# A change to a kernel

A Trainium2 kernel in raw Bass. Each change is traced through the code before it is run; then its result is given, and at the end why.

## The inputs

From the reference program:

~~~python
kernel_name = 'mk_xattn_ffn_d2_seqx_r8_27bf2f'
~~~

The reference program's inputs, by name, type and shape:

~~~text
x: float32 [4, 256, 128]
ctx_1024: float32 [4, 256, 128]
L0_xattn_Wq: float32 [128, 128]
L0_xattn_bq: float32 [128]
L0_xattn_Wk: float32 [128, 128]
L0_xattn_bk: float32 [128]
L0_xattn_Wv: float32 [128, 128]
L0_xattn_bv: float32 [128]
L0_xattn_Wo: float32 [128, 128]
L0_xattn_bo: float32 [128]
L0_ffn_gate_w1: float32 [128, 128]
L0_ffn_gate_b1: float32 [128]
L0_ffn_gate_w2: float32 [8, 128]
L0_ffn_gate_b2: float32 [8]
L0_ffn_W1: float32 [512, 128]
L0_ffn_b1: float32 [512]
L0_ffn_W2: float32 [128, 512]
L0_ffn_b2: float32 [128]
L0_ffn_TW1: float32 [8, 512, 128]
L0_ffn_Tb1: float32 [8, 512]
L0_ffn_TW2: float32 [8, 128, 512]
L0_ffn_Tb2: float32 [8, 128]
L1_xattn_wq_w: float32 [128, 1024]
L1_xattn_wq_b: float32 [1024]
L1_xattn_wk_w: float32 [128, 1024]
L1_xattn_wk_b: float32 [1024]
L1_xattn_wv_w: float32 [128, 1024]
L1_xattn_wv_b: float32 [1024]
L1_xattn_mk: float32 [1, 128, 1024]
L1_xattn_mv: float32 [1, 128, 1024]
L1_xattn_wo_w: float32 [1024, 128]
L1_xattn_wo_b: float32 [128]
L1_ffn_Wr: float32 [128, 8]
L1_ffn_router_bias: float32 [8]
L1_ffn_Wg: float32 [4, 128, 64]
L1_ffn_Wu: float32 [4, 128, 64]
L1_ffn_Wd: float32 [4, 64, 128]
L1_ffn_conv_w: float32 [4, 1, 128]
L1_ffn_conv_b: float32 [128]
~~~

## The kernel

This version passes the check below. Parts that the changes do not touch are left out, as marked.

~~~python
from contextlib import ExitStack
import numpy as np
import concourse.bass as bass
from concourse import mybir
F32 = mybir.dt.float32
BF16 = mybir.dt.bfloat16
ALU = mybir.AluOpType
ACT = mybir.ActivationFunctionType
AX = mybir.AxisListType
P = 128
B, S, D = 4, 256, 128
T = B * S
NT = T // P
TB = S // P
H = 16
DK0 = D // H
DK1 = 64
MEM = 128
KT1 = (S + MEM) // P
E, F = 8, 512
J = P // E
FC = F // P
EM, EI = 4, 64
KC = 4
EPS = 1e-5
BF16_ONES = float(np.array(0x3F803F80, np.uint32).view(np.float32))
CUBIC = 0.044715
SETS = 4
ROWS0 = P // SETS
PACK = {}
def _pack(name, *widths):
    at = 0
    for key, w in widths:
        PACK[key] = (name, at, w)
        at += w
    return at
N_EARLY = _pack("early", ("wk0", D), ("wv0", D), ("wq0", D), ("ident", P), ("bk0", 1), ("bq0", 1),
                ("gb1", 1), ("gb2", 1), ("b1", FC), ("bq1", H // 2), ("bk1", H // 2), ("convw", KC))
N_LATE = _pack("late", ("wo0", D), ("pick", 2 * 32), ("gw1", D), ("gw2", P),
               ("delta", J), ("w1", F), ("w2", FC * D), ("tb1", F), ("tb2", D), ("wgu", 2 * EM * EI),
               ("wd", 2 * D), ("wr", E), ("before", E * E))
ROWS = {}
# ... lines 43 to 46 left out
N_ROWS = _at
def in_group(b, c):
    return c < (H // 2, H // 2, H // 2 - 2, H // 4)[b]
def scaled(b, c):
    return sum(in_group(e, 2 * i) for e in range(B) for i in range(H // 4) if (e, i) <= (b, c // 2))
def schedule():
    units = []
    ring = [0]
    def small(kind, key, readers, banks):
        units.append((kind, key, (banks[ring[0] % len(banks)],), readers))
        ring[0] += 1
    def double(kind, key, readers, banks):
        ring[0] += ring[0] % 2
        at = ring[0] % len(banks)
        units.append((kind, key, banks[at:at + 2], readers))
        ring[0] += 2
    def two(kind, key, readers, banks):
        at = ring[0] % len(banks)
        units.append((kind, key, (banks[at], banks[(at + 1) % len(banks)]), readers))
        ring[0] += 2
    def step(kind, key, engines="v"):
        units.append((kind, key, (), engines))
    fillers = [0]
    def warm(n):
        for _ in range(n):
            units.append(("warm", (fillers[0],), (everything[ring[0] % 8],), "-"))
            fillers[0] += 1
        ring[0] += 1
    def place(todo, banks):
        for kind, key, readers in todo:
            if readers in ("", "A"):
                step(kind, key, "a" if readers else "v")
            elif kind == "a1":
                double(kind, key, readers, banks)
            else:
                small(kind, key, readers, banks)
    everything, wide, narrow0, narrow1 = tuple(range(8)), (0, 1, 2, 3, 4, 5), (4, 5, 6, 7), (0, 1, 7)
    step("moments", (0, 0))
    step("norm", (0, 0))
    for b in range(1, B):
        step("moments", (0, b))
    warm(3)
    for i in range(2):
        small("k0", (0, i), "a", everything)
    small("xt0", (0,), "a", everything)
    warm(2)
    for i in range(2):
        small("q0", (0, i), "v", everything)
    two("a0", (0, 0), "v", everything)
    step("norm", (0, 1))
    for u in range(1, 3):
        two("a0", (0, u), "v", everything)
    small("k0", (1, 0), "a", everything)
    warm(2)
    small("xt0", (1,), "a", everything)
    two("a0", (0, 3), "v", everything)
    small("q0", (1, 0), "a", everything)
    warm(2)
    small("t0", (0, 0), "v", everything)
    warm(1)
    def scores(b, g):
        for u in (2 * g, 2 * g + 1):
            at = 2 * (u % 2)
            units.append(("s0", (b, u), (at, at + 1), "a"))
    dense = {
        (0, 0): [("v0", (0,), "v"), ("k0", (1, 1), "a")],
        (0, 1): [("q0", (1, 1), "a"), ("t0", (0, 1), "v"), ("norm", (0, 2), "")],
        (0, 2): [("k0", (2, 0), "a"), ("v0", (1,), "v"), ("xt0", (2,), "a"), ("norm", (0, 3), "")],
        (0, 3): [("q0", (2, 0), "a"), ("t0", (1, 2), "v")],
        (1, 0): [("k0", (2, 1), "a"), ("v1", (4, 0), "v")],
        (1, 1): [("q0", (2, 1), "a"), ("v1", (4, 1), "v"), ("w0", (0,), "v"), ("moments", (1, 0), "")],
        (1, 2): [("k0", (3, 0), "a"), ("v1", (5, 0), "v"), ("xt0", (3,), "a"), ("norm", (1, 0), "")],
        (1, 3): [("q0", (3, 0), "a"), ("xt1", (0,), "a"), ("t0", (2, 2), "v")],
        (2, 0): [("g1", (0,), "a"), ("k0", (3, 1), "a"), ("v1", (5, 1), "v")],
        (2, 1): [("q0", (3, 1), "a"), ("v1", (6, 0), "v"), ("w0", (1,), "v"), ("moments", (1, 1), "")],
        (2, 2): [("v1", (6, 1), "v"), ("norm", (1, 1), ""), ("v1", (7, 0), "v")],
        (2, 3): [("v1", (7, 1), "v"), ("xt1", (1,), "a"), ("t0", (3, 2), "v")],
        (3, 0): [("g1", (1,), "a"), ("k1", (0, 0), "a"), ("v1", (0, 0), "v")],
        (3, 1): [("k1", (0, 1), "a"), ("v1", (0, 1), "v"), ("w0", (2,), "v"), ("moments", (1, 2), "")],
        (3, 2): [("k1", (0, 2), "a"), ("v1", (1, 0), "v"), ("norm", (1, 2), "")],
        (3, 3): [("xt1", (2,), "a"), ("k1", (0, 3), "a"), ("v1", (1, 1), "v")],
    }
    tops_due = [(b, u) for b in range(B) for u in range(8)][4:]
    for n in range(B * SETS):
        b, g = divmod(n, SETS)
        ahead = 3 if b == 0 else 2
        due, tops_due = tops_due[:ahead], tops_due[ahead:]
        for key in due[:-1]:
            two("a0", key, "v", narrow0)
        scores(b, g)
        for key in due[-1:]:
            two("a0", key, "v", narrow0)
        place(dense[b, g], narrow0)
        if g:
            small("o0", (b, g - 1), "a", narrow0)
        if g == SETS - 1:
            small("o0", (b, g), "a", narrow0)
        if g == 0 and b:
            small("d0", (b - 1,), "v", narrow0)
    small("g1", (B - 2,), "a", wide)
    small("v1", (2, 0), "v", wide)
    small("d0", (B - 1,), "v", wide)
    for c in range(4, 6):
        small("k1", (0, c), "a", wide)
    small("v1", (2, 1), "v", wide)
    small("w0", (B - 1,), "v", wide)
    step("moments", (1, B - 1))
    for c in range(6, H // 2):
        small("k1", (0, c), "a", wide)
    step("norm", (1, B - 1))
    small("k1", (1, 0), "a", wide)
    warm(2)
    small("xt1", (B - 1,), "a", wide)
    for c in range(1, 3):
        small("k1", (1, c), "a", wide)
    small("g1", (B - 1,), "a", wide)
    small("k1", (1, 3), "a", wide)
    small("gc", (), "v", wide)
    small("v1", (3, 0), "v", wide)
    small("mb", (), "v", wide)
    for k in range(4):
        small("m1", (k,), "v", wide)
    def u1(b):
        for c in range(2):
            small("u1", (b, c), "a", wide)
# ... lines 172 to 218 left out
    def at_slot(n, *work):
        finishing.setdefault(n, []).extend(work)
    def gate_up(t):
        return ("gu", (t,), "av"), ("swish", (t,), "")
# ... lines 223 to 247 left out
    def after(n):
        b, c = divmod(n, pairs)
        banks = ((6, 1)[c % 2] if b == B - 1 else 6,)
        if in_group(b, c):
            units.append(("o1", (b, c), banks, "a"))
        else:
            units.append(("o1", (b, c), banks, ""))
            step("head_out", (b, c))
# ... lines 256 to 294 left out
def xattn_ffn_kernel(nc, x, ctx_t, early, late, rows, tw1, tw2, wq1, wk1, wv1, wo1, mem_k, mem_v, out):
    units = schedule()
    index, count, read_count, when_read = {}, {}, {}, {}
    last_of_bank, before = {}, []
    for kind, key, banks, readers in units:
        count[kind] = count.get(kind, 0) + 1
        index[kind, key] = (count[kind], banks)
        before.append([last_of_bank.get(k) for k in banks])
# ... lines 303 to 313 left out
    with ExitStack() as ctx:
        def sb(name, shape, dt=F32):
            return ctx.enter_context(nc.sbuf_tensor(name, shape, dt))
        sems = {}
        def sem(name):
            if name not in sems:
                sems[name] = ctx.enter_context(nc.semaphore(name))
            return sems[name]
        psum = ctx.enter_context(nc.psum_tensor("psum", [P, 8, 512], F32))
# ... lines 323 to 327 left out
        r_w = sb("r_w", [P, 6144])
# ... lines 329 to 334 left out
        q0_sb, k0_sb = (r_k[:, i * 4096:(i + 1) * 4096].rearrange("p (b g s) -> p b g s", b=B, g=SETS)
                        for i in range(2))
# ... lines 337 to 351 left out
        mem_v_sb = r_p[:, 4 * KT1 * S:4 * KT1 * S + H * DK1]
        v0 = r_v[:, 0:NT * H * 32].rearrange("p (t h e) -> p t h e", t=NT, h=H)
        v1 = r_v[:, :].rearrange("p (t n) -> p t n", t=NT)
        conv = r_q[:, 6144:6144 + T]
        router = r_q[:, 7168:7168 + 4 * NT * E].rearrange("p (n t e) -> p n t e", n=4, t=NT)
        margin, ties = (r_q[:, 7424 + i * TB * E * E:7424 + (i + 1) * TB * E * E].rearrange(
            "p (t i j) -> p t i j", t=TB, i=E) for i in range(2))
        ctx_sb = sb("ctx_sb", [P, T])
        early_sb = sb("early_sb", [P, N_EARLY])
        late_sb = sb("late_sb", [P, N_LATE])
        rows_sb = sb("rows_sb", [P, N_ROWS])
        def pk(key, p=P):
            name, at, w = PACK[key]
            return (early_sb if name == "early" else late_sb)[0:p, at:at + w]
# ... lines 366 to 368 left out
        xn = sb("xn", [P, NT, D])
        xt = sb("xt", [P, T])
        stats = sb("stats", [P, NT, 6])
        mv = sb("mv", [P, NT, 2])
# ... lines 373 to 376 left out
        nm0 = sb("nm0", [P, 3, TB, P])
        bias0 = sb("bias0", [P, SETS, 2])
        ident_bf = sb("ident_bf", [P, P], BF16)
        nm_part1 = sb("nm_part1", [P, TB, 2, DK1], BF16)
        nmt1 = sb("nmt1", [P, 2, S], BF16)
        pick_sum = sb("pick_sum", [P, 2, pairs])
        rden1 = sb("rden1", [P, 2, S])
        rden0 = rden1[:, 0, :]
        ones64 = sb("ones64", [P, DK1])
        hsum = sb("hsum", [P, B])
        gate_relu = rden1[:, 1, :]
        gcol = sb("gcol", [P, B])
        gwide = sb("gwide", [P, B, P])
        gdiag = sb("gdiag", [P, B, J])
        mb1 = sb("mb1", [P, FC, B])
        mb1_root = sb("mb1_root", [P, FC, B])
        key_sum = late_sb[:, PACK["w1"][1]:PACK["w1"][1] + 4 * S].rearrange("p (n j s) -> p n j s", n=2, j=2)
        spare_w = [r_w[:, 4608 + i * 256:4864 + i * 256] for i in range(6)]
        hid, hidt, gu_t = spare_w[0:2], spare_w[2:4], spare_w[4:6]
        gu_w = [late_sb[:, PACK["tb1"][1] + i * 256:PACK["tb1"][1] + (i + 1) * 256] for i in range(2)]
        rank = sb("rank", [P, NT, E])
        half_bias = sb("half_bias", [P, E])
        xt_last = r_v[:, 0:S + 4]
        taps = [r_v[:, 512 + k * P:512 + (k + 1) * P] for k in range(KC)]
        cw_sum = sb("cw_sum", [P, 2, NT])
        stay = sb("stay", [P, NT])
        sums_c, inverse_c = sb("sums_c", [P, 32]), sb("inverse_c", [P, 32])
        inverse_rows = nc.dram_tensor("inverse_rows", [2, 2048], F32).ap()
        def row(key):
            at, w = ROWS[key]
            return rows_sb[:, at:at + w]
        ident = pk("ident")
        def o1_columns(b, c):
            first, second = slice(0, S), slice(S, 2 * S)
            return (second, first) if in_group(b, c) else (first, second)
        def nm_buffer(b, part):
            return 2 if (b, part) == (0, 1) else b % 2
        def ready(eng, kind, *key):
            n, banks = index[kind, key]
            eng.wait_ge(sem(kind + "_filled"), n)
            return (banks or index["cv", key][1])[0]
        def bank(n, cols=slice(0, 512), parts_=slice(0, P)):
            return psum[parts_, n, cols]
# ... lines 420 to 423 left out
        def _(sp):
            sp.dma_start(xs[0][:, 0:TB, :], x_tiles[:, 0:TB, :]).then_inc(sem("x_first_loaded"), 16)
            sp.dma_start(early_sb[:, :], early).then_inc(sem("early_loaded"), 16)
            sp.dma_start(ctx_sb[:, 0:S], ctx_t[:, 0:S]).then_inc(sem("ctx_first_loaded"), 16)
            sp.wait_ge(sem("bias0_cleared"), 1)
            at = PACK["bk0"][1]
            biases = early[:, at:at + 2].rearrange("(g j d) n -> j d g n", j=SETS, d=DK0)
            at = PACK["ident"][1]
            for j in range(SETS):
                rows_ = ROWS0 * j
                sp.dma_start(bias0[rows_:rows_ + DK0, :, :], biases[j]).then_inc(sem("bias0_loaded"), 16)
                sp.dma_start(bias0[rows_ + DK0:rows_ + DK0 + SETS, :, :].rearrange("p g n -> p (g n)"),
                             early[0:2 * SETS:2, at:at + 2 * SETS]).then_inc(sem("bias0_loaded"), 16)
            sp.dma_start(xs[0][:, TB:NT, :], x_tiles[:, TB:NT, :]).then_inc(sem("x_loaded"), 16)
            sp.dma_start(ctx_sb[:, S:T], ctx_t[:, S:T]).then_inc(sem("ctx_loaded"), 16)
            sp.dma_start(rows_sb[:, :], rows.broadcast_to([P, N_ROWS])).then_inc(sem("rows_loaded"), 16)
            sp.dma_start(late_sb[:, :], late).then_inc(sem("late_loaded"), 16)
            sp.dma_start(wv1_sb, wv1).then_inc(sem("wv1_loaded"), 16)
            half = tw_sb[0].shape[1] // 2
            for i, w in enumerate((tw1, tw2)):
                for j in range(2):
                    sp.dma_start(tw_sb[i][:, j * half:(j + 1) * half], w[:, j * half:(j + 1) * half]).then_inc(
                        sem("tw_loaded"), 16)
                if i == 0:
                    sp.dma_start(wk1_sb, wk1).then_inc(sem("wk1_loaded"), 16)
            sp.dma_start(wq1_sb, wq1).then_inc(sem("wq1_loaded"), 16)
            sp.dma_start(wo1_sb, wo1).then_inc(sem("wo1_loaded"), 16)
            for i in range(2):
                sp.wait_ge(sem("s0_filled"), (B - 1 + i) * 8)
                for j in range(2):
                    sp.dma_start(kb[i][j * DK1:(j + 1) * DK1, :, S:keys], mem_k[:, j::2, :]).then_inc(
                        sem("mem_k_loaded"), 16)
            sp.wait_ge(sem("y1_filled"), B)
            sp.dma_start(mem_v_sb, mem_v).then_inc(sem("memv_loaded"), 16)
            for b in range(B):
                if b == 0:
                    sp.wait_ge(sem("sums_c_cleared"), 1)
                group = sum(in_group(b, c) for c in range(pairs))
                sp.wait_ge(sem("o1_read_a"), when_read["o1", (b, group - 1), "a"])
                blocks, cols = group * S // 32, slice(0, group * S)
                for j in range(2):
                    sp.dma_start(sums_c[j * DK1:j * DK1 + blocks, :],
                                 sums1[j * DK1:j * DK1 + 1, cols].rearrange("p (n x) -> p n x", x=32)).then_inc(
                                     sem("sums1_gathered"), 16)
                sp.wait_ge(sem("inverse1_ready"), b + 1)
                sp.dma_start(inverse_rows.rearrange("j (n x) -> (j n) x", x=32), inverse_c[:, :]).then_inc(
                    sem("inverse1_written"), 16)
                sp.wait_ge(sem("inverse1_written"), 16 * (b + 1))
                if b:
# ... lines 473 to 482 left out
        def _(pe):
            def matmul(o, w, m, start=True, stop=True):
                return nc.tensor.matmul(o, w, m, start=start, stop=stop, skip_group_check=True)
            def k0(o, b, i):
                if b == 0:
                    pe.wait_ge(sem("ctx_first_loaded"), 16)
                    pe.wait_ge(sem("pads_filled"), 1)
                elif b == 1:
                    pe.wait_ge(sem("ctx_loaded"), 16)
                for j in range(2):
                    mm = matmul(bank(o, slice(j * S, (j + 1) * S)), pad_k[:, 2 * i + j, :],
                                ctx_sb[:, b * S:(b + 1) * S])
                return mm
            def v0_(o, half):
                for t in range(4):
                    at = half * 512 + t * P
                    mm = matmul(bank(o, slice(t * P, (t + 1) * P)), ctx_sb[:, at:at + P], pk("wv0"))
                return mm
            def transposes(layer, o, b):
                pe.wait_ge(sem("xn_ready"), layer * B + b + 1)
                for t in range(TB):
                    mm = nc.tensor.transpose(bank(o, slice(t * P, (t + 1) * P)), xn[:, b * TB + t, :], ident)
                return mm
            def q0(o, b, i):
                pe.wait_ge(sem("xt0_read_a"), b + 1)
                if b == 0:
                    pe.wait_ge(sem("pads_filled"), 2)
                for j in range(2):
                    mm = matmul(bank(o, slice(j * S, (j + 1) * S)), pad_q[:, 2 * i + j, :], xt[:, b * S:(b + 1) * S])
                return mm
            def tops(ap):
                return ap.bitcast(BF16)[:, 1::2]
            def row_group(u, j):
                at = ROWS0 * (2 * (u % 2) + j)
                return u // 2, slice(at, at + ROWS0)
            def a0(o, b, u):
                for kind in ("q0", "k0"):
                    who = "v" if kind == "q0" and b == 0 else "a"
                    pe.wait_ge(sem(f"{kind}_read_{who}"), when_read[kind, (b, u // 4), who])
                for qt in range(TB):
                    for j in range(2):
                        g, rows_ = row_group(u, j)
                        mm = matmul(bank(index["a0", (b, u)][1][j], slice(qt * S, (qt + 1) * S)),
                                    tops(q0_sb[rows_, b, g, qt * P:(qt + 1) * P]), tops(k0_sb[rows_, b, g, :]))
                return mm
            def t0(o, b, part):
                pe.wait_ge(sem("a0_read_v"), 16 * b + (16 if part else 8))
                for qt in range(TB):
                    mm = nc.tensor.transpose(bank(o, slice(qt * P, (qt + 1) * P)), nm0[:, nm_buffer(b, part), qt, :],
                                             ident)
                return mm
            def s0(o, b, u):
                pe.wait_ge(sem("t0_read_v"), b + 2 if b or u >= 4 else 1)
                for kt in range(TB):
                    for j in range(2):
                        g, rows_ = row_group(u, j)
                        mm = matmul(bank(o + j, slice(kt * S, (kt + 1) * S)), k0_sb[rows_, b, g, kt * P:(kt + 1) * P],
                                    q0_sb[rows_, b, g, :])
                return mm
            def o0(o, b, g):
                if b % 2 == 0 and g == 0:
                    pe.wait_ge(sem("v0_read_v"), b // 2 + 1)
                pe.wait_ge(sem("s0_read_a"), 8 * b + 2 * g + 2)
                for kt in range(TB):
                    for j in range(4):
                        pair = 8 * b + 2 * g + j // 2
                        mm = matmul(bank(o, slice(0, S), slice(32 * j, 32 * j + 32)),
                                    v0[:, b * TB + kt, 4 * g + j, :], p0[:, pair % 4, j % 2, kt, :],
                                    start=(kt == 0), stop=(kt == TB - 1))
                return mm
            def d0(o, b):
                if b == 0:
                    pe.wait_ge(sem("late_loaded"), 16)
                pe.wait_ge(sem("o0_read_a"), 4 * b + 4)
                for i in range(2):
                    for g in range(4):
                        mm = matmul(bank(o, slice(i * S, (i + 1) * S), slice(32 * g, 32 * g + 32)),
                                    pk("pick")[:, i * 32:(i + 1) * 32], u0[b % 2][:, g * S:(g + 1) * S])
                return mm
            def w0(o, b):
                pe.wait_ge(sem("d0_read_v"), b + 1)
                for t in range(TB):
                    mm = matmul(bank(o, slice(t * P, (t + 1) * P)), heads0[b % 2][:, t * P:(t + 1) * P], pk("wo0"))
                return mm
            def v1_(o, t, half):
                pe.wait_ge(sem("wv1_loaded"), 16)
                return matmul(bank(o), ctx_sb[:, t * P:(t + 1) * P], wv1_sb[:, half * 512:(half + 1) * 512])
            def k1(o, b, c):
                pe.wait_ge(sem("wk1_loaded"), 16)
                return matmul(bank(o, slice(0, S)), wk1_sb[:, c * P:(c + 1) * P], ctx_sb[:, b * S:(b + 1) * S])
            def g1(o, b):
                pe.wait_ge(sem("xt1_read_a"), b + 1)
                return matmul(bank(o, slice(0, S)), pk("gw1"), xt[:, b * S:(b + 1) * S])
            def gc(o):
                pe.wait_ge(sem("g1_read_a"), B)
                return matmul(bank(o, slice(0, B)), pk("gw2"), hsum[:, :])
            def mb(o):
                pe.wait_ge(sem("gc_read_v"), 1)
                for c in range(FC):
                    mm = matmul(bank(o, slice(c * B, (c + 1) * B)), pk("tb1")[:, c * P:(c + 1) * P], gcol[:, :])
                return mm
            def merge(i, o, k):
                if i == 0 and k == 0:
                    pe.wait_ge(sem("tw_loaded"), 4 * 16)
                    pe.wait_ge(sem("gdiag_ready"), 1)
                for n in range(8):
                    at = (k * 8 + n) * P if i == 0 else (n * FC + k) * P
                    mm = matmul(bank(o, slice(n * B * J, (n + 1) * B * J)), tw_sb[i][:, at:at + P],
                                gdiag[:, :, :].rearrange("p b j -> p (b j)"))
                return mm
            def u1(o, b, c2):
                if b == 0 and c2 == 0:
                    pe.wait_ge(sem("m1_read_v"), 4)
                for j in range(2):
                    c = 2 * c2 + j
                    mm = matmul(bank(o, slice(j * S, (j + 1) * S)), mw1[:, b, c * P:(c + 1) * P],
                                xt[:, b * S:(b + 1) * S])
                return mm
            def y1(o, b):
                if b == 0:
                    pe.wait_ge(sem("m2_read_v"), 4)
                pe.wait_ge(sem("ffy_ready"), b + 1)
                for t in range(TB):
                    for c in range(FC):
                        matmul(bank(o, slice(t * P, (t + 1) * P)), ff_y[b][:, c * S + t * P:c * S + (t + 1) * P],
                               mw2[:, c, b, :], start=(c == 0), stop=False)
                    mm = matmul(bank(o, slice(t * P, (t + 1) * P)), gwide[:, b, :], pk("tb2"), start=False)
                return mm
            def project(o, cols, w, c, of):
                for j in range(2):
                    mm = matmul(bank(o, cols, slice(j * DK1, (j + 1) * DK1)),
                                w[:, c * P + j * DK1:c * P + (j + 1) * DK1], of)
                return mm
            def q1(o, b, c):
                pe.wait_ge(sem("wq1_loaded"), 16)
                pe.wait_ge(sem("xt2_read_a"), b + 1)
                return project(o, slice(0, S), wq1_sb, c, xt[:, b * S:(b + 1) * S])
            def qk(o, b, c):
                pe.wait_ge(sem("wq1_loaded"), 16)
                pe.wait_ge(sem("wk1_loaded"), 16)
                pe.wait_ge(sem("xt2_read_a"), b + 1)
                project(o, slice(0, S), wq1_sb, c, xt[:, b * S:(b + 1) * S])
                return project(o, slice(S, 2 * S), wk1_sb, c, ctx_sb[:, b * S:(b + 1) * S])
            def a1(o, b, c, qt):
                for kind in ("qk",) if b >= 2 else ("q1", "k1"):
                    pe.wait_ge(sem(f"{kind}_read_a"), when_read[kind, (b, c), "a"])
                pe.wait_ge(sem("mem_k_loaded"), 4 * 16)
                for j in range(2):
                    rows_ = slice(j * DK1, (j + 1) * DK1)
                    mm = matmul(bank(o + j, slice(0, keys)), tops(qa[b % 2][rows_, c, qt * P:(qt + 1) * P]),
                                tops(kb[b % 2][rows_, c, :]))
                return mm
            def t1(o, b):
                pe.wait_ge(sem("nm_part1_ready"), b + 1)
                pe.wait_ge(sem("ident_ready"), 1)
                for qt in range(TB):
                    mm = nc.tensor.transpose(bank(o, slice(0, P)).bitcast(BF16)[:, qt * P:(qt + 1) * P],
                                             nm_part1[:, qt].rearrange("p j n -> p (j n)"), ident_bf[:, :])
                return mm
# ... lines 642 to 682 left out
            def w1(o, b):
                pe.wait_ge(sem("wo1_loaded"), 16)
                for c in range(H // 2):
                    if in_group(b, c):
                        pe.wait_ge(sem("ct1_scaled"), scaled(b, c))
                    else:
                        pe.wait_ge(sem("o1_read_v"), when_read["o1", (b, c), "v"])
                    for t in range(TB):
                        mm = matmul(bank(o, slice(t * P, (t + 1) * P)), ct1[b % 2][:, c, t * P:(t + 1) * P],
                                    wo1_sb[:, c * D:(c + 1) * D], start=(c == 0 and t == 0),
                                    stop=(c == H // 2 - 1))
                return mm
            def xt3_tile(t):
                if t < NT - TB:
                    return xt[:, t * P:(t + 1) * P]
                at = KC + (t - NT + TB) * P
                return xt_last[:, at:at + P]
            def rt(o, b):
                pe.wait_ge(sem("xt3_read_a"), b + 1)
                for t in range(TB):
                    mm = matmul(bank(o, slice(t * E, (t + 1) * E)), xt3_tile(b * TB + t), pk("wr"))
                return mm
            def gu(o, t):
                return matmul(bank(o), xt3_tile(t), pk("wgu"))
            def ht(o, t):
                pe.wait_ge(sem("hid_ready"), t + 1)
                for c in range(2):
                    mm = nc.tensor.transpose(bank(o, slice(c * P, (c + 1) * P)), hid[t % 2][:, c * P:(c + 1) * P],
                                             ident)
                return mm
            def cv(o, t):
                pe.wait_ge(sem("taps_ready"), 1)
                for k in range(KC):
                    at = k + 1 + (t - NT + TB) * P
                    mm = matmul(bank(o, slice(0, D)), xt_last[:, at:at + P], taps[k], start=(k == 0), stop=False)
                return mm
            def f3(o, t):
                if t < NT - TB:
                    pe.wait_ge(sem("conv_ready"), t // TB + 1)
                    matmul(bank(o, slice(0, D)), conv[:, t * P:(t + 1) * P], ident, stop=False)
                else:
                    pe.wait_ge(sem("through_ready"), t - NT + TB + 1)
                    for i in (t, t - NT + TB):
                        matmul(bank(o, slice(0, D)), ident, xs[2][:, i, :], start=False, stop=False)
                pe.wait_ge(sem("ht_read_a"), t + 1)
                for c in range(2):
                    mm = matmul(bank(o, slice(0, D)), hidt[t % 2][:, c * P:(c + 1) * P],
                                pk("wd")[:, c * D:(c + 1) * D], start=False, stop=(c == 1))
                return mm
            def warm(o, n):
                if n == 0:
                    pe.wait_ge(sem("warm_cleared"), 1)
                return matmul(bank(o), gwide[:, 0, :], gwide[:, :, :].rearrange("p b n -> p (b n)"))
            emit = {
                "warm": warm,
                "k0": k0, "v0": v0_, "q0": q0, "a0": a0, "t0": t0, "s0": s0, "o0": o0, "d0": d0, "w0": w0,
                "v1": v1_, "k1": k1, "g1": g1, "gc": gc, "mb": mb, "u1": u1, "y1": y1, "q1": q1, "qk": qk, "a1": a1, "t1": t1,
                "s1": s1, "o1": o1, "w1": w1, "rt": rt, "gu": gu, "ht": ht, "cv": cv, "f3": f3,
                "m1": lambda o, k: merge(0, o, k), "m2": lambda o, k: merge(1, o, k),
                "xt0": lambda o, h: transposes(0, o, h), "xt1": lambda o, h: transposes(1, o, h),
                "xt2": lambda o, h: transposes(2, o, h), "xt3": lambda o, h: transposes(3, o, h),
            }
            for (kind, key, banks, _), earlier in zip(units, before):
                if not banks:
                    if kind == "f3":
                        f3(index["cv", key][1][0], *key).then_inc(sem("f3_filled"), 1)
                    continue
                for reads in earlier:
                    for name, n in reads or ():
                        pe.wait_ge(sem(name), n)
                emit[kind](banks[0], *key).then_inc(sem(kind + "_filled"), 1)
        @block.scalar
        def _(act):
            def done(ins, kind):
                return ins.then_inc(sem(kind + "_read_a"), 1)
            act.wait_ge(sem("early_loaded"), 16)
            act.wait_ge(sem("pads_cleared"), 1)
            def spread(to, of):
                nc.scalar.activation(to.rearrange("p g (j r) -> p g j r", j=SETS)[:, :, :, 0:DK0],
                                     of.rearrange("p (g j d) -> p g j d", g=SETS, j=SETS), ACT.Copy).then_inc(
                                         sem("pads_filled"), 1)
            spread(pad_k, pk("wk0"))
            spread(pad_q, pk("wq0"))
            for kind, key, banks, readers in units:
                if "a" not in readers:
                    continue
                o = ready(act, kind, *key) if banks else None
                if kind in ("k0", "q0"):
                    b, i = key
                    to, bias = (k0_sb, bias0[:, :, 0]) if kind == "k0" else (q0_sb, bias0[:, :, 1])
                    if b == 0:
                        act.wait_ge(sem("bias0_loaded"), 2 * SETS * 16)
                    for j in range(2):
                        g = 2 * i + j
                        ins = nc.scalar.activation(to[:, b, g, :], bank(o, slice(j * S, (j + 1) * S)), ACT.Identity,
                                                   bias=bias[:, g:g + 1])
                    done(ins, kind)
                elif kind in ("xt0", "xt1", "xt2", "xt3"):
                    layer, b = int(kind[2]), key[0]
                    if layer == 1:
                        act.wait_ge(sem("q0_filled"), 2 * (b + 1))
                    if layer == 2:
                        act.wait_ge(sem("u1_filled"), 2 * (b + 1))
                    if layer == 3:
                        kind2 = "qk" if b >= 2 else "q1"
                        act.wait_ge(sem(kind2 + "_filled"), index[kind2, (b, H // 2 - 1)][0])
                    to = xt[:, b * S:(b + 1) * S]
                    if layer == 3 and b == B - 1:
                        act.wait_ge(sem("taps_ready"), 1)
                        to = xt_last[:, KC:KC + S]
                    done(nc.scalar.activation(to, bank(o, slice(0, S)), ACT.Copy), kind)
                elif kind == "s0":
                    b, u = key
                    n = 8 * b + u
                    if n >= 4:
                        act.wait_ge(sem("o0_filled"), (n - 4) // 2 + 1)
                    nc.scalar.activation(p0[:, n % 4].rearrange("p j k s -> p j (k s)"), psum[:, o:o + 2, :], ACT.Exp,
                                         scale=float(DK0) ** -0.5).then_inc(sem("s0_read_a"), 1)
                elif kind == "o0":
                    b, g = key
                    if b >= 2 and g == 0:
                        act.wait_ge(sem("d0_filled"), b - 1)
                    nc.scalar.activation(u0[b % 2][:, g * S:(g + 1) * S], bank(o, slice(0, S)),
                                         ACT.Copy).then_inc(sem("o0_read_a"), 1)
                elif kind == "g1":
                    b = key[0]
                    if b:
                        act.wait_ge(sem("g1_read_a"), b)
                    done(nc.scalar.activation(gate_relu, bank(o, slice(0, S)), ACT.Relu, bias=pk("gb1"),
                                              accum_out=hsum[:, b:b + 1]), kind)
                elif kind in ("k1", "q1"):
                    b, c = key
                    if kind == "k1" and c == 0:
                        act.wait_ge(sem("s0_filled"), (B - 1 + b) * 8)
                    if kind == "q1" and c == 0 and b < 2:
                        act.wait_ge(sem("m2_filled"), 4)
                    to = (kb if kind == "k1" else qa)[b % 2]
                    bias = pk("bk1" if kind == "k1" else "bq1")
                    done(nc.scalar.activation(to[:, c, 0:S], bank(o, slice(0, S)), ACT.Identity,
                                              bias=bias[:, c:c + 1]), kind)
                elif kind == "qk":
                    b, c = key
                    act.wait_ge(sem("s1_filled"), index["s1", (b - 2, c)][0])
                    nc.scalar.activation(qa[b % 2][:, c, :], bank(o, slice(0, S)), ACT.Identity,
                                         bias=pk("bq1")[:, c:c + 1])
                    done(nc.scalar.activation(kb[b % 2][:, c, 0:S], bank(o, slice(S, 2 * S)), ACT.Identity,
                                              bias=pk("bk1")[:, c:c + 1]), kind)
                elif kind == "u1":
                    b, c2 = key
                    if b == 0 and c2 == 0:
                        act.wait_ge(sem("mb_read_v"), 1)
                        act.wait_ge(sem("w0_filled"), B)
                        act.wait_ge(sem("m1_filled"), 4)
                    for j in range(2):
                        c = 2 * c2 + j
# ... lines 838 to 842 left out
                elif kind == "tanh":
                    b = key[0]
                    act.wait_ge(sem("cubic_ready"), b + 1)
                    nc.scalar.activation(ff_y[b], ff_y[b], ACT.Tanh,
                                         scale=0.7978845608028654).then_inc(sem("tanh_ready"), 1)
                elif kind == "s1":
                    b, c = key
                    n = pairs * b + c
                    if n >= 2:
                        act.wait_ge(sem("o1_filled"), n - 1)
                    elif n == 0:
                        act.wait_ge(sem("y1_filled"), B)
                    at = 2 * (n % 2)
                    nc.scalar.activation(p1[:, at:at + 2].rearrange("p n k s -> p n (k s)"), scores1, ACT.Exp,
                                         scale=float(DK1) ** -0.5).then_inc(sem("s1_read_a"), 1)
                elif kind == "o1":
                    b, c = key
                    if b == 0 and c == 0:
                        act.wait_ge(sem("y1_filled"), B)
                    if b and c == 0:
                        act.wait_ge(sem("sums1_gathered"), 2 * 16 * b)
                    if b >= 2 and c == 0:
                        act.wait_ge(sem("w1_filled"), b - 1)
                    done(nc.scalar.activation(out_and_sums[:, 0:2 + b % 2:1 + b % 2, c, :],
                                              bank(o).rearrange("p (n s) -> p n s", n=2), ACT.Copy), kind)
                elif kind == "rt":
                    b = key[0]
                    tiles = slice(b * TB, (b + 1) * TB)
                    nc.scalar.activation(router[:, 0, tiles].rearrange("p t e -> p (t e)"), bank(o, slice(0, TB * E)),
                                         ACT.Tanh, scale=0.5).then_inc(sem("rt_read_a"), 1)
                    act.wait_ge(sem("rt_read_a"), b + 1)
                    act.wait_ge(sem("half_bias_ready"), 1)
                    nc.scalar.activation(router[:, 2, tiles], router[:, 0, tiles], ACT.Copy, bias=0.5,
                                         scale=0.5).then_inc(sem("sigmoid_ready"), 1)
                elif kind == "through":
                    t = key[0]
                    act.wait_ge(sem("gates_ready"), B)
                    act.wait_ge(sem("f3_read_v"), NT - TB - 2)
                    nc.scalar.activation(xs[2][:, t, :], xn[:, t, :], ACT.Identity, scale=stay[:, t:t + 1])
                    nc.scalar.activation(xs[2][:, t - NT + TB, :], xn[:, t, :], ACT.Relu,
                                         scale=router[:, 3, t, EM + 3:EM + 4]).then_inc(sem("through_ready"), 1)
                elif kind == "gu":
                    t = key[0]
                    if t >= 2:
                        act.wait_ge(sem("gu_read_v"), t - 1)
                    nc.scalar.activation(gu_t[t % 2], bank(o, slice(0, 256)), ACT.Tanh,
                                         scale=0.5).then_inc(sem("gu_read_a"), 1)
                elif kind == "ht":
                    t = key[0]
                    if t >= 2:
                        act.wait_ge(sem("f3_filled"), t - 1)
                    nc.scalar.activation(hidt[t % 2], bank(o, slice(0, 256)), ACT.Copy).then_inc(sem("ht_read_a"), 1)
        @block.gpsimd
        def _(pool):
            steps = [0]
            def then(ins):
                steps[0] += 1
                ins.then_inc(sem("pool_step"), 1)
                pool.wait_ge(sem("pool_step"), steps[0])
            nc.gpsimd.memset(gwide[:, :, :].rearrange("p b n -> p (b n)"), 0.0).then_inc(sem("warm_cleared"), 1)
            nc.gpsimd.memset(bias0[:, :, :].rearrange("p g n -> p (g n)"), 0.0).then_inc(sem("bias0_cleared"), 1)
            nc.gpsimd.memset(r_o[:, 3072:4096], 0.0).then_inc(sem("pads_cleared"), 1)
            then(nc.gpsimd.memset(minus_half[:, :], -0.5))
            nc.gpsimd.memset(nm0[:, :, :, :].rearrange("p i t m -> p (i t m)"), 0.0).then_inc(sem("nm0_cleared"), 1)
            def inverse_root(layer, b):
                if layer * B + b:
                    pool.wait_ge(sem("rstd_ready"), layer * B + b)
                t = slice(b * TB, (b + 1) * TB)
                pool.wait_ge(sem("mv_ready"), layer * B + b + 1)
                then(nc.gpsimd.tensor_scalar(veps[:, t], mv[:, t, 1], EPS, None, ALU.add))
                nc.gpsimd.tensor_tensor(rstd[:, t], veps[:, t], minus_half[:, t], ALU.pow).then_inc(sem("rstd_ready"), 1)
            inverse_root(0, 0)
            pool.wait_ge(sem("rstd_ready"), 1)
            pool.wait_ge(sem("xn_ready"), 1)
            nc.gpsimd.memset(v0[:, :, :, :].rearrange("p t h e -> p (t h e)"), 1.0).then_inc(sem("v0_ones"), 1)
            pool.wait_ge(sem("v0_ones"), 1)
            for b in range(1, B):
                inverse_root(0, b)
            pool.wait_ge(sem("rstd_ready"), B)
            nc.gpsimd.memset(ones64[:, :], 1.0).then_inc(sem("ones64_ready"), 1)
            pool.wait_ge(sem("ones64_ready"), 1)
            pool.wait_ge(sem("early_loaded"), 16)
            spots = ident.rearrange("p (j r n c) -> p j r n c", j=2, n=2, c=pairs)[:, :, 0]
            for j in range(2):
                then(nc.gpsimd.tensor_tensor(pick_sum[:, j, :], spots[:, j, 0, :], spots[:, j, 1, :], ALU.add))
            then(nc.gpsimd.tensor_tensor(pick_sum[:, 0, :], pick_sum[:, 0, :], pick_sum[:, 1, :], ALU.add))
            nc.gpsimd.tensor_copy(pick_max, pick_sum[:, 0, :].unsqueeze(2).to_broadcast([P, pairs, P])).then_inc(
                sem("pick_max_ready"), 1)
            nc.gpsimd.memset(sums_c[:, :], 1.0).then_inc(sem("sums_c_cleared"), 1)
            nc.gpsimd.memset(nm_part1[:, :, :, :].rearrange("p t j n -> p (t j n)"), 0.0).then_inc(
                sem("nm_part1_cleared"), 1)
            pool.wait_ge(sem("rows_loaded"), 16)
            nc.gpsimd.tensor_scalar(half_bias[:, :], row("rb"), 0.5, None, ALU.add).then_inc(sem("half_bias_ready"), 1)
            def add_bias(layer, b, key):
                for t in range(b * TB, (b + 1) * TB):
                    ins = nc.gpsimd.tensor_tensor(xb[layer][:, t, :], xs[layer][:, t, :], row(key), ALU.add)
                ins.then_inc(sem("bias_added"), 1)
            for b in range(B):
                pool.wait_ge(sem("xn_ready"), b + 1)
                add_bias(0, b, "bo0")
            for b in range(B):
                inverse_root(1, b)
                pool.wait_ge(sem("xn_ready"), B + b + 1)
                add_bias(1, b, "b2")
            for b in range(B):
                inverse_root(2, b)
                pool.wait_ge(sem("xn_ready"), 2 * B + b + 1)
                add_bias(2, b, "bo1")
            def prepare_taps():
                pool.wait_ge(sem("o1_filled"), pairs)
                pool.wait_ge(sem("early_loaded"), 16)
                for k in range(KC):
                    then(nc.gpsimd.tensor_scalar(taps[k], ident, pk("convw")[:, k:k + 1], None, ALU.mult))
                nc.gpsimd.memset(xt_last[:, 0:KC], 0.0).then_inc(sem("taps_ready"), 1)
            def finish_bias(b):
                pool.wait_ge(sem("xn_ready"), 3 * B + b + 1)
                add_bias(3, b, "convb")
                pool.wait_ge(sem("bias_added"), 3 * B + b + 1)
            pool.wait_ge(sem("y1_filled"), B)
            for b in range(B):
                for hp in range(H // 2 - 1 if b == B - 1 else H // 2):
                    pair = pairs * b + hp
                    pool.wait_ge(sem("s1_read_a"), pair + 1)
                    if pair >= 2:
                        pool.wait_ge(sem("o1_filled"), pair - 1)
                    n = 2 * (pair % 2)
                    to = key_sum[:, pair % 2]
                    then(nc.gpsimd.tensor_tensor(to, p1[:, n:n + 2, 0, :], p1[:, n:n + 2, 1, :], ALU.add))
                    nc.gpsimd.tensor_tensor(to, to, p1[:, n:n + 2, 2, :], ALU.add).then_inc(sem("key_sum_ready"), 1)
                    if b and hp == (2 if b == B - 1 else 4):
                        inverse_root(3, b - 1)
# ... lines 974 to 980 left out
        def _(dve):
            steps = [0]
            def then(ins):
                steps[0] += 1
                ins.then_inc(sem("vector_step"), 1)
                dve.wait_ge(sem("vector_step"), steps[0])
            def signal(ins, kind):
                return ins.then_inc(sem(kind + "_read_v"), 1)
            def moments(layer, b):
                src = xs[layer]
                for t in range(b * TB, (b + 1) * TB):
                    ins = nc.vector.bn_stats(stats[:, t, :], src[:, t, :])
                then(ins)
                for t in range(b * TB, (b + 1) * TB):
                    ins = nc.vector.bn_aggr(mv[:, t, :], stats[:, t, :])
                ins.then_inc(sem("mv_ready"), 1)
            def normalise(layer, b):
                dve.wait_ge(sem("rstd_ready"), layer * B + b + 1)
                if layer:
                    dve.wait_ge(sem(f"xt{layer - 1}_filled"), b + 1)
                for t in range(b * TB, (b + 1) * TB):
                    ins = nc.vector.tensor_scalar(xn[:, t, :], xs[layer][:, t, :], mv[:, t, 0:1], rstd[:, t:t + 1],
                                                  ALU.subtract, ALU.mult)
                ins.then_inc(sem("xn_ready"), 1)
            def cubic(b):
                dve.wait_ge(sem("u1_read_a"), 2 * b + 2)
                nc.vector.scalar_tensor_tensor(ff_y[b], ff_y[b], 1.0, ff_u[b], ALU.add, ALU.mult).then_inc(
                    sem("cubic_ready"), 1)
            def gate(b):
                dve.wait_ge(sem("tanh_ready"), b + 1)
                nc.vector.scalar_tensor_tensor(ff_y[b], ff_y[b], 1.0, ff_u[b], ALU.add, ALU.mult).then_inc(
                    sem("ffy_ready"), 1)
# ... lines 1013 to 1049 left out
            def gates(b):
                dve.wait_ge(sem("route_ready"), b + 1)
                both = slice(b * TB, (b + 1) * TB)
                cw = router[:, 3, both]
                then(nc.vector.scalar_tensor_tensor(cw[:, :, EM:], cw[:, :, EM:], 2.0, cw_sum[:, 1, both].unsqueeze(
                    2).to_broadcast([P, TB, E - EM]), ALU.mult, ALU.mult))
                nc.vector.tensor_tensor(stay[:, both], cw[:, :, EM], cw[:, :, EM + 2], ALU.add).then_inc(
                    sem("gates_ready"), 1)
# ... lines 1058 to 1071 left out
            for kind, key, banks, readers in units:
# ... lines 1073 to 1106 left out
                elif kind == "q0":
                    b, i = key
                    dve.wait_ge(sem("bias0_loaded"), 2 * SETS * 16)
                    signal(nc.vector.tensor_tensor(
                        q0_sb[:, b, 2 * i:2 * i + 2, :], bank(o).rearrange("p (j s) -> p j s", j=2),
# ... lines 1112 to 1253 left out
                elif kind == "weigh":
# ... lines 1255 to 1260 left out
                    nc.vector.scalar_tensor_tensor(
                        hid[t % 2].rearrange("p (e i) -> p e i", e=EM), w.rearrange("p (e i) -> p e i", e=EM),
                        cw_sum[:, 1, t:t + 1],
                        router[:, 3, t, 0:EM].unsqueeze(2).to_broadcast([P, EM, EI]), ALU.mult, ALU.mult).then_inc(
                            sem("hid_ready"), 1)
                elif kind == "f3":
# ... lines 1267 to 1275 left out
def _layout(inp):
    g = {k: np.ascontiguousarray(np.asarray(v)) for k, v in inp.items()}
    def cols(v, n=P):
        return np.ascontiguousarray(v.reshape(-1, n).T)
# ... lines 1280 to 1298 left out
    pack["delta"] = np.tile(np.eye(J, dtype=np.float32), (E, 1))
# ... lines 1300 to 1308 left out
    pack["before"] = np.tile(np.tril(np.ones((E, E), np.float32), -1).reshape(1, -1), (P, 1))
# ... lines 1310 to 1327 left out
def kernel(**inputs):
# ... lines 1329 to 1332 left out
    for name, a in _layout(inputs).items():
        a = np.ascontiguousarray(a)
        arrays[f"in_{name}"] = a
        args.append(nc.dram_tensor(f"in_{name}", a.shape, F32, kind="ExternalInput").ap())
    args.append(nc.dram_tensor("out_x", (T, D), F32, kind="ExternalOutput").ap())
# ... lines 1338 to 1341 left out
~~~

## The check

Each version is built for the chip and then run in the instruction-level simulator with its race detector on. The run must end, and the outputs must be finite and agree with the reference within bounds. A version can fail by a data race, a semaphore race, a deadlock, NaN or inf, wrong values, a read of memory that it has not written, or a refusal by the build. The simulator fills memory that was never written with NaN and refuses most reads of bytes that still belong to an earlier tile.

## Change 1, to the kernel above

~~~diff
--- before.py
+++ after.py
@@ -110,15 +110,15 @@
             units.append(("s0", (b, u), (at, at + 1), "a"))
     dense = {
         (0, 0): [("v0", (0,), "v"), ("k0", (1, 1), "a")],
-        (0, 1): [("q0", (1, 1), "a"), ("t0", (0, 1), "v"), ("norm", (0, 2), "")],
-        (0, 2): [("k0", (2, 0), "a"), ("v0", (1,), "v"), ("xt0", (2,), "a"), ("norm", (0, 3), "")],
-        (0, 3): [("q0", (2, 0), "a"), ("t0", (1, 2), "v")],
-        (1, 0): [("k0", (2, 1), "a"), ("v1", (4, 0), "v")],
-        (1, 1): [("q0", (2, 1), "a"), ("v1", (4, 1), "v"), ("w0", (0,), "v"), ("moments", (1, 0), "")],
-        (1, 2): [("k0", (3, 0), "a"), ("v1", (5, 0), "v"), ("xt0", (3,), "a"), ("norm", (1, 0), "")],
-        (1, 3): [("q0", (3, 0), "a"), ("xt1", (0,), "a"), ("t0", (2, 2), "v")],
-        (2, 0): [("g1", (0,), "a"), ("k0", (3, 1), "a"), ("v1", (5, 1), "v")],
-        (2, 1): [("q0", (3, 1), "a"), ("v1", (6, 0), "v"), ("w0", (1,), "v"), ("moments", (1, 1), "")],
+        (0, 1): [("q0", (1, 1), "a"), ("t0", (0, 1), "v"), ("kd", (), "a"), ("norm", (0, 2), "")],
+        (0, 2): [("xt0", (2,), "a"), ("v0", (1,), "v"), ("qd", (2,), "a"), ("norm", (0, 3), "")],
+        (0, 3): [("xt0", (3,), "a"), ("t0", (1, 2), "v"), ("qd", (3,), "a")],
+        (1, 0): [("v1", (4, 0), "v")],
+        (1, 1): [("v1", (4, 1), "v"), ("w0", (0,), "v"), ("moments", (1, 0), "")],
+        (1, 2): [("v1", (5, 0), "v"), ("norm", (1, 0), "")],
+        (1, 3): [("xt1", (0,), "a"), ("t0", (2, 2), "v")],
+        (2, 0): [("g1", (0,), "a"), ("v1", (5, 1), "v")],
+        (2, 1): [("v1", (6, 0), "v"), ("w0", (1,), "v"), ("moments", (1, 1), "")],
         (2, 2): [("v1", (6, 1), "v"), ("norm", (1, 1), ""), ("v1", (7, 0), "v")],
         (2, 3): [("v1", (7, 1), "v"), ("xt1", (1,), "a"), ("t0", (3, 2), "v")],
         (3, 0): [("g1", (1,), "a"), ("k1", (0, 0), "a"), ("v1", (0, 0), "v")],
@@ -395,6 +395,9 @@
         hid, hidt, gu_t = spare_w[0:2], spare_w[2:4], spare_w[4:6]
         gu_w = [late_sb[:, PACK["tb1"][1] + i * 256:PACK["tb1"][1] + (i + 1) * 256] for i in range(2)]
         rank = sb("rank", [P, NT, E])
+        kd_sb = r_w[:, 4608:4608 + 2 * S]
+        qd_sb = [r_w[:, 5120 + i * S:5120 + (i + 1) * S] for i in range(2)]
+        dense_rows = nc.dram_tensor("dense_rows", [2, 2, P, S], F32).ap()
         half_bias = sb("half_bias", [P, E])
         xt_last = r_v[:, 0:S + 4]
         taps = [r_v[:, 512 + k * P:512 + (k + 1) * P] for k in range(KC)]
@@ -448,6 +451,22 @@
                     sp.dma_start(wk1_sb, wk1).then_inc(sem("wk1_loaded"), 16)
             sp.dma_start(wq1_sb, wq1).then_inc(sem("wq1_loaded"), 16)
             sp.dma_start(wo1_sb, wo1).then_inc(sem("wo1_loaded"), 16)
+            def spread_heads(i, b, to, done):
+                heads = dense_rows[i, b - 2].rearrange("(g j d) s -> j d g s", j=SETS, d=DK0)
+                for j in range(SETS):
+                    sp.dma_start(to[ROWS0 * j:ROWS0 * j + DK0, b, :, :], heads[j]).then_inc(sem(done), 16)
+            sp.wait_ge(sem("kd_read_a"), 1)
+            sp.dma_start(dense_rows[0].rearrange("b p s -> p b s"), kd_sb.rearrange("p (b s) -> p b s", b=2)).then_inc(
+                sem("kd_written"), 16)
+            sp.wait_ge(sem("kd_written"), 16)
+            sp.wait_ge(sem("rest_filled"), 2)
+            for b in range(2, B):
+                spread_heads(0, b, k0_sb, f"k0_spread_{b}")
+            for b in range(2, B):
+                sp.wait_ge(sem("qd_read_a"), b - 1)
+                sp.dma_start(dense_rows[1, b - 2], qd_sb[b - 2]).then_inc(sem("qd_written"), 16)
+                sp.wait_ge(sem("qd_written"), 16 * (b - 1))
+                spread_heads(1, b, q0_sb, f"q0_spread_{b}")
             for i in range(2):
                 sp.wait_ge(sem("s0_filled"), (B - 1 + i) * 8)
                 for j in range(2):
@@ -510,6 +529,11 @@
                 for j in range(2):
                     mm = matmul(bank(o, slice(j * S, (j + 1) * S)), pad_q[:, 2 * i + j, :], xt[:, b * S:(b + 1) * S])
                 return mm
+            def kd(o):
+                return matmul(bank(o), pk("wk0"), ctx_sb[:, 2 * S:4 * S])
+            def qd(o, b):
+                pe.wait_ge(sem("xt0_read_a"), b + 1)
+                return matmul(bank(o, slice(0, S)), pk("wq0"), xt[:, b * S:(b + 1) * S])
             def tops(ap):
                 return ap.bitcast(BF16)[:, 1::2]
             def row_group(u, j):
@@ -517,6 +541,9 @@
                 return u // 2, slice(at, at + ROWS0)
             def a0(o, b, u):
                 for kind in ("q0", "k0"):
+                    if b >= 2:
+                        pe.wait_ge(sem(f"{kind}_spread_{b}"), SETS * 16)
+                        continue
                     who = "v" if kind == "q0" and b == 0 else "a"
                     pe.wait_ge(sem(f"{kind}_read_{who}"), when_read[kind, (b, u // 4), who])
                 for qt in range(TB):
@@ -734,7 +761,7 @@
                     pe.wait_ge(sem("warm_cleared"), 1)
                 return matmul(bank(o), gwide[:, 0, :], gwide[:, :, :].rearrange("p b n -> p (b n)"))
             emit = {
-                "warm": warm,
+                "warm": warm, "kd": kd, "qd": qd,
                 "k0": k0, "v0": v0_, "q0": q0, "a0": a0, "t0": t0, "s0": s0, "o0": o0, "d0": d0, "w0": w0,
                 "v1": v1_, "k1": k1, "g1": g1, "gc": gc, "mb": mb, "u1": u1, "y1": y1, "q1": q1, "qk": qk, "a1": a1, "t1": t1,
                 "s1": s1, "o1": o1, "w1": w1, "rt": rt, "gu": gu, "ht": ht, "cv": cv, "f3": f3,
@@ -777,10 +804,18 @@
                         ins = nc.scalar.activation(to[:, b, g, :], bank(o, slice(j * S, (j + 1) * S)), ACT.Identity,
                                                    bias=bias[:, g:g + 1])
                     done(ins, kind)
+                elif kind == "kd":
+                    done(nc.scalar.activation(kd_sb, bank(o), ACT.Identity, bias=pk("bk0")), kind)
+                elif kind == "qd":
+                    done(nc.scalar.activation(qd_sb[key[0] - 2], bank(o, slice(0, S)), ACT.Identity, bias=pk("bq0")),
+                         kind)
                 elif kind in ("xt0", "xt1", "xt2", "xt3"):
                     layer, b = int(kind[2]), key[0]
                     if layer == 1:
-                        act.wait_ge(sem("q0_filled"), 2 * (b + 1))
+                        if b < 2:
+                            act.wait_ge(sem("q0_filled"), 2 * (b + 1))
+                        else:
+                            act.wait_ge(sem("qd_filled"), b - 1)
                     if layer == 2:
                         act.wait_ge(sem("u1_filled"), 2 * (b + 1))
                     if layer == 3:
@@ -919,6 +954,13 @@
             for b in range(1, B):
                 inverse_root(0, b)
             pool.wait_ge(sem("rstd_ready"), B)
+            nc.gpsimd.memset(q0_sb[:, 2:4, :, :].rearrange("p b g s -> p (b g s)"), 0.0).then_inc(
+                sem("rest_filled"), 1)
+            pool.wait_ge(sem("bias0_loaded"), 2 * SETS * 16)
+            pool.wait_ge(sem("rest_filled"), 1)
+            nc.gpsimd.tensor_copy(
+                k0_sb[:, 2:4, :, :],
+                bias0[:, :, 0:1].unsqueeze(1).to_broadcast([P, 2, SETS, S])).then_inc(sem("rest_filled"), 1)
             nc.gpsimd.memset(ones64[:, :], 1.0).then_inc(sem("ones64_ready"), 1)
             pool.wait_ge(sem("ones64_ready"), 1)
             pool.wait_ge(sem("early_loaded"), 16)
~~~

### Trace

**Step 1. The hunks in order.**
- `dense`: drops `k0` and `q0` for batches 2 and 3 (eight units), adds `kd`, `qd(2)`, `qd(3)`, and moves `xt0(3)` from slot (1,2) to (0,3). The PSUM ring shifts.
- Buffers: `kd_sb` is `r_w` 4608:5120, `qd_sb` is 5120:5376 and 5376:5632, and `dense_rows` is DRAM [2,2,128,256].
- SP: waits `kd_read_a`, `kd_written`, `rest_filled`, `qd_read_a`, `qd_written`; issues 16 spreading DMAs into `k0_sb` and `q0_sb`.
- PE: functions `kd` and `qd`; `a0` for b >= 2 waits on the spread semaphores.
- ACT: two evacuations; the `xt1` wait is split at b = 2.
- Pool: a memset of `q0_sb[:, 2:4]` and a broadcast copy into `k0_sb[:, 2:4]`, counted on `rest_filled`.

**Step 2. Units and banks.** `place` calls `small(kind, key, readers, banks)` for the three new units, each with one bank from 4..7. `kd` writes `bank(o)`, 512 fp32, exactly one bank. `qd` writes 256 columns. The ring moves by 3 - 8 = -5, an odd shift. `double` evens the ring by `ring[0] += ring[0] % 2`, and `two` wraps by modulo. Reuse is guarded by `before`, built from `last_of_bank`, and PE runs `for reads in earlier: ... pe.wait_ge`. Those waits follow the new order. The lines filling `read_count` are left out; the naming `kd_read_a` agrees with `done(..., kind)`.

**Step 3. Inputs of `kd` and `qd`.** `kd` has no wait of its own and reads `ctx_sb[:, 512:1024]` and `pk("wk0")`. Is `ctx_loaded` waited first? `k0(1,0)` stands in the preamble, before slot (0,1), and waits `ctx_loaded` at 16 on PE. The early pack is covered because `pads_filled` is raised by ACT after `early_loaded`. `qd(2)` waits `xt0_read_a` >= 3; `xt0(2)` is first in slot (0,2). `qd(3)` waits for 4; `xt0(3)` precedes it in (0,3). `norm(0,3)` closes slot (0,2), so `xn_ready` reaches 4 without a later unit.

**Step 4. Evacuation.** ACT writes `kd_sb` [128,512] with bias `pk("bk0")`, a [128,1] operand, and `qd_sb[0]`, `qd_sb[1]` with `bq0`. Row order is (g j d), the order `biases` uses for the same columns. Does anyone else own `r_w` 4608:5632 then? `spare_w` is the printed tenant, and its users `hid`, `hidt`, `gu_t` come at the router end, long after. The other tenants of `r_w` are in left-out lines and are not guessed at.

**Step 5. DRAM write and read back.** SP waits `kd_read_a` 1, then writes `dense_rows[0]` as p,b,s from a source p,(b s): [128,2,256] on both sides. It waits `kd_written` at 16 before reading, which is the ordering the Trainium skill's DMA page requires of a DMA that reads what another wrote. For q, b = 2 waits `qd_read_a` 1 and `qd_written` 16; b = 3 waits 2 and 32. The second write starts only after 16 is reached, so increments cannot mix.

**Step 6. Spread shapes.** `heads` is [4, 8, 4, 256] (j,d,g,s). The destination `to[32j:32j+8, b, :, :]` is [8,4,256], and partitions come from dim 0 alone. For j = 0, 1, 3 the rows are 0:8, 32:40, 96:104, inside the row groups `a0` and `s0` use. Each spread semaphore belongs to one tensor and batch and gets 4 × 16 = 64, the full count `SETS * 16` that `a0` awaits. Out-of-order completion among the four therefore does no harm.

**Step 7. The remaining rows.** Matmuls read all 32 rows of a group, so rows 8..31 need contents. For k, the old ACT result was projection plus `bias0[:, g, 0]`: the bias in rows 0..7, a one at row 8+g, zero elsewhere. The copy broadcasts `bias0[:, :, 0:1]` as [P,1,4,1] to [P,2,4,256], giving those same values; the spread then replaces rows 0..7. For q, index 1 takes the odd columns of even identity rows, all zero, so a memset of 0 matches. Both instructions are SBUF only, legal for Pool.

**Step 8. Pool against SP.** Could the copy land after a spread? The memset raises `rest_filled` to 1, Pool waits it, and the copy raises 2. SP waits 2 before any spread. The copy waits `bias0_loaded` at 128, all eight transfers. PE waits only for the spread, but that DMA was issued after both fills, so PE is ordered behind them too.

**Step 9. Consumers.** `a0(2,0)` first appears at n = 4, slot (1,0), as twelve `a0` units of `tops_due` go in slots 0..3. `q0_spread_2` depends on `qd(2)` in slot (0,2), and `q0_spread_3` on slot (0,3). `t0(2,2)` waits `a0_read_v` 48, behind PE's spread waits, so the DVE update of q0, whose lines are left out, follows the DMAs. `s0` waits `t0_read_v` b+2, unchanged. No engine waits for a later unit.

**Step 10. SP queue and deadlock.** The new waits stand before the `mem_k` waits. `mem_k` needs `s0_filled` 24, then 32; batch 2 scores need the spreads, which SP issues earlier. Pool reaches `rest_filled` after `rstd_ready` 4, which needs only moments and norm(0,0). The large weight loads are already issued. No cycle appears.

**Step 11. Removed counts.** `q0_filled` now ends at 4. The `xt1` wait asks 2 and 4 for b = 0, 1, then `qd_filled` 1 and 2. Leaving 2(b+1) in place would have asked for 6; the split removes that. The `when_read` keys for batches 2 and 3 are skipped by `continue`. Any use of `q0_filled` or `k0_filled` in left-out lines cannot be checked.

**Step 12. Buffer reuse.** `xt0(3)` earlier writes only `xt[:, 768:1024]`; its next writer, `xt1(3)`, waits `qd_filled` 2. `norm(1,3)` still waits `xt0_filled` 4. Later overwrites of batches 2 and 3 in `r_k` wait on `s0_filled`, which implies the spreads have landed.

**Step 13. Forecast.** No fault follows from the printed lines. The riskiest new access is the partial-row DMA over the Pool-filled heads, closed by `sp.wait_ge(sem("rest_filled"), 2)` before it and the 64-count wait in `a0` after it. What remains open is the early tenancy of `r_w` from 4608. A pass is expected.

Verdict before the run: it passes the check (chance of passing: 77 in 100).

### Result

The version passed the check. It also gave the right result on a Trainium2 chip.

## Why change 1 passed

A near version failed with a semaphore race:

~~~text
SemaphoreRace: SP (I-98) increments semaphore 120:q0_spread from 64 to 80 and is not ordered after PE (I-478)'s wait for it >= 64, which can be met by SP (I-91) (incremented it to 16), SP (I-92) (incremented it to 32), SP (I-93) (incremented it to 48), SP (I-94) (incremented it to 64) and also by SP (I-92) (incremented it to 32), SP (I-93) (incremented it to 48), SP (I-94) (incremented it to 64) and this update: on hardware the wait may pass after either.
~~~

From that version to this one:

~~~diff
--- before.py
+++ after.py
@@ -462,10 +462,10 @@
             sp.wait_ge(sem("rest_filled"), 2)
             for b in range(2, B):
-                spread_heads(0, b, k0_sb, "k0_spread")
+                spread_heads(0, b, k0_sb, f"k0_spread_{b}")
             for b in range(2, B):
                 sp.wait_ge(sem("qd_read_a"), b - 1)
                 sp.dma_start(dense_rows[1, b - 2], qd_sb[b - 2]).then_inc(sem("qd_written"), 16)
                 sp.wait_ge(sem("qd_written"), 16 * (b - 1))
-                spread_heads(1, b, q0_sb, "q0_spread")
+                spread_heads(1, b, q0_sb, f"q0_spread_{b}")
             for i in range(2):
                 sp.wait_ge(sem("s0_filled"), (B - 1 + i) * 8)
@@ -543,5 +543,5 @@
                 for kind in ("q0", "k0"):
                     if b >= 2:
-                        pe.wait_ge(sem(f"{kind}_spread"), SETS * 16 * (b - 1 if kind == "q0" else 2))
+                        pe.wait_ge(sem(f"{kind}_spread_{b}"), SETS * 16)
                         continue
                     who = "v" if kind == "q0" and b == 0 else "a"
~~~

The easiest place to break is the hand-over of spread rows from SP to PE. For each of batches 2 and 3, `spread_heads` issues four DMAs of 16, and SP goes on to batch 3 without waiting for PE. PE's wait for 64 is safe because each batch has its own semaphore, `f"q0_spread_{b}"`: it ends at 64, and `a0` waits `SETS * 16`, which is 64, so the wait needs all four transfers.

The near version put both q batches on `q0_spread`. PE's batch 2 wait was for 64, while batch 3's first transfer took the count from 64 to 80, as the message names. SP's waits between them, on `qd_read_a` and `qd_written`, order nothing after PE's wait. The Trainium skill's DMA page states the deciding rule: DMAs in flight on one semaphore can fill its count with each other's partial increments. The shared `k0_spread` was awaited at 128, its whole total, and the message names only `q0_spread`.

The trace in hindsight. Step 6 decided it: one semaphore per tensor and batch, 64 posted and 64 awaited, with out-of-order completion harmless. Recounted: 16 spread DMAs, twelve `a0` units from `tops_due` in slots 0..3 before batch 2's first, `t0(2,2)` waiting for 48. Step 13 ranked the filled rows as the riskiest access, yet it also named the 64-count wait as a closing line. Steps 2, 4, 9, 11 and 12 leaned on left-out lines: the building of `read_count`, other tenants of `r_w`, the DVE update of q0, other users of the old counts, and the overwriting of `r_k`. The passing run settles these doubts for the simulator; the chip run showed a right result.

To carry over. When a change feeds PE through several batches of DMAs that SP issues without waiting for PE, check that each awaited count is the whole total its semaphore can reach, or that later increments are ordered after the wait or after the increments that the wait counted.
